# A change to a kernel

A Trainium2 kernel in raw Bass. Each change is traced through the code before it is run; then its result is given, and at the end why.

## The inputs

From the reference program:

~~~python
kernel_name = 'mk_xattn_seq_d1_seqx_r2_56a0f2'
~~~

The reference program's inputs, by name, type and shape:

~~~text
x: float32 [16, 256, 512]
ctx_1024: float32 [16, 256, 512]
L0_xattn_Wk: float32 [512, 512]
L0_xattn_bk: float32 [512]
L0_xattn_Wv: float32 [512, 512]
L0_xattn_bv: float32 [512]
L0_xattn_Wo: float32 [512, 512]
L0_xattn_bo: float32 [512]
L0_xattn_gammas: float32 [16, 1, 1]
L0_xattn_ln1_w: float32 [512]
L0_xattn_ln1_b: float32 [512]
L0_xattn_W1: float32 [2048, 512]
L0_xattn_b1: float32 [2048]
L0_xattn_W2: float32 [512, 2048]
L0_xattn_b2: float32 [512]
L0_xattn_ln2_w: float32 [512]
L0_xattn_ln2_b: float32 [512]
~~~

## The kernel

This version passes the check below. Parts that the changes do not touch are left out, as marked.

~~~python
from contextlib import ExitStack
import concourse.bass as bass
from concourse import mybir
F32 = mybir.dt.float32
F32R = mybir.dt.float32r
I32 = mybir.dt.int32
ALU = mybir.AluOpType
ACT = mybir.ActivationFunctionType
P = 128
NEG = -1e32
EPS_LN = 1e-5
TE_MIN = 1e-5
R_TINY = 1e-30
def build(nc, x_rows, x_t, ctx_t, wk, bk, wv, bv, wo, bo, gammas, ln1_w, ln1_b,
          w1, b1, w2, b2, ln2_w, ln2_b, out):
    B, S, D = x_rows.shape
    H = gammas.shape[0]
    F = b1.shape[1] * P
    DK = D // H
    KT = D // P
    RT = S // P
    NQ = D // P
    HQ = P // DK
    FT = F // P
    SCALE = 1.0 / float(DK) ** 0.5
    assert RT == 2 and HQ == 4 and NQ == 4 and S == 256 and FT == 16 and B % 2 == 0 and B >= 8
    R = P // HQ
    NB = S // R
    WIDTH = [R * (b + 1) for b in range(NB)]
    ORDER = [b for n in range(NB // 2) for b in (NB // 2 + n, NB // 2 - 1 - n)]
    W_AT = {b: sum(WIDTH[a] + 1 for a in ORDER[:n]) for n, b in enumerate(ORDER)}
    QW = sum(WIDTH) + NB
    PAIR = QW // (NB // 2)
    SLOT = {b: b - NB // 2 if b >= NB // 2 else NB - 1 - b for b in range(NB)}
    S_GROUPS = ((7, 2, 0), (6, 4), (5, 3, 1))
    NS = len(S_GROUPS)
    P_AT = {b: P * b if b < NB // 2 else P * (NB // 2) + S * (b - NB // 2) for b in range(NB)}
    PW = P_AT[NB - 1] + S
# ... lines 39 to 42 left out
    zi_out = nc.dram_tensor("zi_out", (NQ, P, NB), F32, kind="Internal").ap()
# ... lines 44 to 46 left out
    with ExitStack() as whole:
        def sem(name):
            return whole.enter_context(nc.semaphore(name))
        def tensor(name, shape, dt=F32, stack=whole):
            return stack.enter_context(nc.sbuf_tensor(name, shape, dt))
        bank = [whole.enter_context(nc.psum_tensor(f"bank{i}", [P, 512], F32)) for i in range(8)]
        s_bank, pt_bank, av_bank, pj_bank, h_bank, y_bank = bank[0:2], bank[2], bank[3], bank[4], bank[5], bank[6:8]
        with ExitStack() as loaded:
            wk_raw, wv_raw, wo_raw = (tensor(n, [P, KT, D], F32, loaded) for n in ("wk_raw", "wv_raw", "wo_raw"))
            xc_raw = tensor("xc_raw", [P, KT, 2, S], F32, loaded)
            ring_raw = tensor("ring_raw", [P, 8, 2, 512], F32, loaded)
# ... lines 58 to 69 stand in the diff
        mask = tensor("mask", [P, S])
        dist = tensor("dist", [P, S])
# ... lines 72 to 78 stand in the diff
        pt_sb = tensor("pt_sb", [P, 3, P * NB // 2])
        v_sb = tensor("v_sb", [P, 2, RT, D])
        zi_row = tensor("zi_row", [P, 2, R * NB])
        cc_sb = tensor("cc_sb", [P, 2, S])
        cc_hi = tensor("cc_hi", [P, NQ, S], F32R)
        cc_lo = tensor("cc_lo", [P, NQ, S], F32R)
        u_sb = tensor("u_sb", [P, RT, D])
        h_sb = tensor("h_sb", [P, 2, S])
        bo_bc, l1w_bc, l1b_bc, l2w_bc, l2b_bc = (
            tensor(n, [P, D]) for n in ("bo_bc", "l1w_bc", "l1b_bc", "l2w_bc", "l2b_bc"))
        bk_col, bv_col, b2_col, nb2_col = (tensor(n, [P, KT]) for n in ("bk_col", "bv_col", "b2_col", "nb2_col"))
# ... lines 90 to 92 left out
        m1, nm1, zi, gz, m2, nm2, z2 = (tensor(n, [P, NQ, NB]) for n in ("m1", "nm1", "zi", "gz", "m2", "nm2", "z2"))
# ... lines 94 to 123 left out
        ahead_ok = sem("ahead_ok")
        ahead_out = [sem(f"ahead_out{n}") for n in range(2)]
# ... lines 126 to 131 stand in the diff
        nm1_ok = sem("nm1_ok")
        e1_ok = sem("e1_ok")
# ... lines 134 to 184 left out
        TURN_BANKS = ((h_bank, pj_bank), (pj_bank, h_bank))
        def made(i):
            return RT * sum(b not in AHEAD for b in range(i))
        def three_passes(dst, a_hi, a_lo, b_hi, b_lo, start, stop):
# ... lines 189 to 194 stand in the diff
        def over_batches(first, step, final):
# ... lines 196 to 206 left out
        RING_AT = {pair: n for n, pair in enumerate(RING)}
# ... lines 208 to 214 left out
        def _(sp):
# ... lines 216 to 263 left out
            sp.dma_start(bk_col[:], bk).then_inc(bk_in, 16)
# ... lines 265 to 381 left out
        def _(pe):
            def queries_keys(i, c):
                on = slice(P * c, P * c + P)
                if i == 0 and c == 0:
                    for n in range(2):
                        pe.wait_ge(xc_lo_ok, n + 1)
                        for k in range(KT):
                            mm = three_passes(pj_bank[:, S * n:S * n + S], wk_hi[:, k, on], wk_lo[:, k, on],
                                              xc_hi[:, k, n], xc_lo[:, k, n], k == 0, k == KT - 1)
                else:
                    if c == 0:
                        pe.wait_ge(xc_lo_ok, 2 * i + 2)
                    for k in range(KT):
                        hi, lo = (part[:, k].rearrange("p n s -> p (n s)") for part in (xc_hi, xc_lo))
                        mm = three_passes(pj_bank[:], wk_hi[:, k, on], wk_lo[:, k, on], hi, lo,
                                          k == 0, k == KT - 1)
                mm.then_inc(qk_mm, 1)
            def values(i, t, to=pj_bank):
                if i == 0 and t == 0:
                    pe.wait_ge(w_lo_ok, 1)
                at = slice(P * t, P * t + P)
                for k in range(KT):
                    mm = three_passes(to[:], xc_hi[:, k, 1, at], xc_lo[:, k, 1, at], wv_hi[:, k], wv_lo[:, k],
                                      k == 0, k == KT - 1)
                mm.then_inc(v_mm, 1)
            def values_ahead(k, t):
# ... lines 408 to 413 left out
                at = slice(P * t, P * t + P)
                for m in range(KT):
                    mm = nc.tensor.matmul((h_bank, y_bank[0])[t][:], ahead_c[k % 2][:, m, at], ahead_w[:, m],
                                          start=m == 0, stop=m == KT - 1)
                mm.then_inc(ahead_mm, 1)
            def project_rows(i, t, to=pj_bank):
# ... lines 420 to 422 left out
                at = slice(P * t, P * t + P)
                for k in range(KT):
# ... lines 425 to 438 stand in the diff
                                              qk_sb[on, c % 2, 0, R * b:R * b + R],
                                              qk_sb[on, c % 2, 1, S - WIDTH[b]:S], start=True, stop=True,
                                              skip_group_check=True)
                    at += WIDTH[b]
                mm.then_inc(s_mm, 1)
            def transposes(i, c, n):
                pe.wait_ge(p_ok, 16 * i + HQ * c + (2, 4, 4)[n])
                if not (i == 0 and c == 0 and n == 0):
                    pe.wait_ge(pt_ok, 12 * i + 3 * c + n)
                for m in range(NB // 2):
                    at = (P_AT[m], P_AT[m + NB // 2] + P, P_AT[m + NB // 2])[n]
                    mm = nc.tensor.transpose(pt_bank[:, P * m:P * m + P], p_sb[:, at:at + P], ident[:])
                mm.then_inc(pt_mm, 1)
            def attend(i, c):
# ... lines 453 to 460 left out
                upper = pt_sb[:, 0:2].rearrange("p n (b h r) -> p (n b) h r", h=HQ, r=R)
                lower = pt_sb[:, 2].rearrange("p (b h r) -> p b h r", h=HQ, r=R)
                for part in range(2):
                    for h in range(HQ):
                        feat = DK * (HQ * c + h)
                        on = slice(DK * h, DK * h + DK)
                        lhs = v_sb[:, i % 2, 1 - part, feat:feat + DK]
                        if part == 0:
                            nc.tensor.matmul(av_bank[on, 0:S], lhs, upper[:, :, h],
                                             start=True, stop=False, skip_group_check=True)
                        else:
                            mm = nc.tensor.matmul(av_bank[on, P:S], lhs, lower[:, :, h],
                                                  start=False, stop=True, skip_group_check=True)
                mm.then_inc(av_mm, 1)
            def turn_rows(i, half):
                to = TURN_BANKS[i == B - 1][half]
                if half == 0:
                    pe.wait_ge(x1_ok, RT * i + RT)
# ... lines 479 to 485 stand in the diff
                                                 rows[:, i % 2, t, P * (2 * half + k):P * (2 * half + k) + P], ident[:])
                mm.then_inc(xt_mm, 1)
            def hidden(i, p):
# ... lines 489 to 501 left out
                for r in range(2):
                    for k in range(KT):
                        hi, lo = (w[:, P * k:P * k + P] for w in pair_weights(i, p, 0, r))
                        mm = three_passes(h_bank[:, S * r:S * r + S], hi, lo, xt_hi[:, k], xt_lo[:, k],
                                          k == 0, k == KT - 1)
                mm.then_inc(h_mm, 1)
            def add_hidden(i, p):
                g = NP * i + p
                pe.wait_ge(h_lo_ok, g + 1)
                at = RING_AT.get((i, p))
                if at is None:
                    pe.wait_ge(spare_in[p][1], 16)
                elif g >= 2:
                    pe.wait_ge(w2_in[at % 2], 16 * (at // 2))
                def add(p, r, t):
                    f = 2 * p + r
                    if f == 0 and i > 0:
                        pe.wait_ge(y_ok, RT * (i - 1) + t + 1)
                    on = slice(P * t, P * t + P)
                    hi, lo = pair_weights(i, p, 1, r)
                    return three_passes(y_bank[t][:], h_hi[:, p % 2, r, on], h_lo[:, p % 2, r, on], hi, lo,
                                        f == 0, f == FT - 1)
                if g == NP * B - 2:
                    add(p, 0, 0)
                    add(p, 1, 0)
                elif g == NP * B - 1:
                    add(p, 0, 0)
                    add(p, 1, 0).then_inc(y_step, 2)
                    for q in (p - 1, p):
                        add(q, 0, 1)
                        mm = add(q, 1, 1)
                    mm.then_inc(y_step, 1)
                else:
                    for r in range(2):
                        for t in range(RT):
                            mm = add(p, r, t)
                    mm.then_inc(y_step, 1)
            def first():
# ... lines 540 to 552 stand in the diff
                scores(0, 2, 0)
                scores(0, 2, 1)
# ... lines 555 to 561 stand in the diff
                transposes(0, 0, 2)
                attend(0, 0)
# ... lines 564 to 566 left out
                transposes(0, 1, 0)
                scores(0, 3, 2)
# ... lines 569 to 575 stand in the diff
                scores(1, 0, 0)
# ... lines 577 to 583 stand in the diff
                transposes(0, 2, 2)
                attend(0, 2)
                values_ahead(2, 1)
                scores(1, 1, 0)
# ... lines 588 to 594 stand in the diff
                transposes(0, 3, 2)
                pe.wait_ge(v_ok, 2)
                values(1, 0, y_bank[1])
                attend(0, 3)
                scores(1, 2, 0)
                scores(1, 2, 1)
# ... lines 601 to 607 stand in the diff
                transposes(1, 0, 1)
                pe.wait_ge(u_ok, 1)
                queries_keys(1, 3)
# ... lines 611 to 618 left out
                hidden(0, 0)
                transposes(1, 1, 0)
# ... lines 621 to 627 stand in the diff
                attend(1, 1)
            def step(i, now, last, ffn, done, ahead):
# ... lines 630 to 639 left out
                if ffn:
                    add_hidden(i - 2, 1)
                if now:
                    scores(i, 0, 2)
                if last:
# ... lines 645 to 651 stand in the diff
                if last:
# ... lines 653 to 663 stand in the diff
                    transposes(i - 1, 3, 0)
                if ffn:
# ... lines 666 to 670 left out
                if ffn:
                    add_hidden(i - 2, 3)
                if now:
                    scores(i, 1, 2)
                if last:
# ... lines 676 to 682 stand in the diff
                if last:
                    attend(i - 1, 3)
                if ffn:
# ... lines 686 to 692 stand in the diff
                    transposes(i, 0, 0)
                if ffn:
# ... lines 695 to 701 left out
                if ffn:
                    add_hidden(i - 2, 5)
                if now:
                    scores(i, 2, 2)
                    transposes(i, 0, 2)
# ... lines 707 to 713 stand in the diff
                if now:
# ... lines 715 to 721 left out
                if ffn:
                    add_hidden(i - 2, 6)
# ... lines 724 to 730 left out
                if ffn:
                    add_hidden(i - 2, 7)
                if now:
                    transposes(i, 1, 2)
                if last:
# ... lines 736 to 750 stand in the diff
                hidden(ffn, 2)
                transposes(last, 2, 0)
                add_hidden(ffn, 1)
# ... lines 754 to 756 left out
                add_hidden(ffn, 2)
# ... lines 758 to 760 left out
                add_hidden(ffn, 3)
                transposes(last, 3, 1)
                hidden(ffn, 5)
                transposes(last, 3, 2)
# ... lines 765 to 771 stand in the diff
                add_hidden(ffn, 5)
# ... lines 773 to 776 left out
                add_hidden(ffn, 6)
                hidden(last, 0)
                add_hidden(ffn, 7)
                hidden(last, 1)
                add_hidden(last, 0)
            pe.wait_ge(wk_lo_ok, 1)
            queries_keys(0, 0)
            over_batches(first, step, final)
        @block.scalar
        def _(act):
# ... lines 787 to 790 left out
            def qk_copy(i, c):
                act.wait_ge(qk_mm, NQ * i + c + 1)
                if c >= 2:
# ... lines 794 to 799 stand in the diff
                act.wait_ge(v_mm, made(i) + t + 1)
                if t == 0 and i >= 2:
# ... lines 802 to 808 left out
            def first_exp(i, c):
                act.wait_ge(nm1_ok, NQ * i + c + 1)
                if NQ * i + c >= 2:
                    act.wait_ge(p_ok, HQ * (NQ * i + c - 1))
                for b in ORDER:
                    at = slice(W_AT[b], W_AT[b] + WIDTH[b] + 1)
                    e = nc.scalar.activation(w_sb[:, c % 2, at], s_sb[:, c % 2, at], ACT.Exp, scale=SCALE,
                                             bias=nm1[:, c, b:b + 1])
                e.then_inc(e1_ok, 1)
            def effect(i, c):
                act.wait_ge(r_ok, NQ * i + c + 1)
                nc.scalar.activation(w_sb[:, c % 2], w_sb[:, c % 2], ACT.Ln, bias=tiny[:]).then_inc(log_ok, 1)
# ... lines 821 to 824 left out
            def second_exp(i, c, half):
                if half == 0:
                    act.wait_ge(nm2_ok, NQ * i + c + 1)
                if c >= 1 or i > 0:
                    act.wait_ge(pt_mm, 12 * i + 3 * (c - 1) + (1 if half == 0 else 3))
                for b in range(NB // 2 * half, NB // 2 * half + NB // 2):
                    at = P_AT[b] + (P if b < NB // 2 else S) - WIDTH[b]
                    e = nc.scalar.activation(p_sb[:, at:at + WIDTH[b]],
                                             w_sb[:, c % 2, W_AT[b]:W_AT[b] + WIDTH[b]], ACT.Exp, scale=SCALE,
                                             bias=nm2[:, c, b:b + 1], accum_out=z2[:, c, b:b + 1])
                    if b % 2 == 1:
                        e.then_inc(p_ok, 1)
# ... lines 837 to 849 left out
            def concat_high(i, c):
                act.wait_ge(cc_ok, NQ * i + c + 1)
                if c == 0 and i > 0:
                    act.wait_ge(wo_mm, RT * i)
                nc.scalar.activation(cc_hi[:, c], cc_sb[:, c % 2], ACT.Identity,
                                     bias=bv_col[:, c:c + 1]).then_inc(cc_hi_ok, 1)
            def deviation1(i):
# ... lines 857 to 859 left out
                nc.scalar.activation(rstd1[:], mv1[:, :, 1], ACT.Ln, bias=eps[:]).then_inc(ve1_ok, 1)
                act.wait_ge(ve1_ok, i + 1)
                nc.scalar.activation(rstd1[:], rstd1[:], ACT.Exp, scale=-0.5).then_inc(rstd1_ok, 1)
            def last_deviation(t):
                act.wait_ge(mv2_ok, RT * (B - 1) + t + 1)
                act.wait_ge(out_ok, RT * (B - 1))
                nc.scalar.activation(rstd2[:, t:t + 1], mv2[:, t, 1:2], ACT.Ln, bias=eps[:]).then_inc(ve2_ok, 1)
                act.wait_ge(ve2_ok, B + t)
                nc.scalar.activation(rstd2[:, t:t + 1], rstd2[:, t:t + 1], ACT.Exp, scale=-0.5).then_inc(rstd2_ok, 1)
            def deviation2(i):
# ... lines 870 to 872 left out
                nc.scalar.activation(rstd2[:], mv2[:, :, 1], ACT.Ln, bias=eps[:]).then_inc(ve2_ok, 1)
                act.wait_ge(ve2_ok, i + 1)
                nc.scalar.activation(rstd2[:], rstd2[:], ACT.Exp, scale=-0.5).then_inc(rstd2_ok, 1)
            def rows_high(i, half):
# ... lines 877 to 882 left out
                for k in (2 * half, 2 * half + 1):
                    nc.scalar.activation(xt_hi[:, k], of[:, S * (k % 2):S * (k % 2) + S], ACT.Identity,
                                         bias=nb2_col[:, k:k + 1]).then_inc(xt_hi_ok, 1)
# ... lines 886 to 891 left out
            def relu(i, p):
# ... lines 893 to 898 left out
                for r in range(2):
                    e = nc.scalar.activation(h_sb[:, r], h_bank[:, S * r:S * r + S], ACT.Relu,
                                             bias=b1_col[:, 2 * p + r:2 * p + r + 1])
# ... lines 902 to 911 left out
            def first():
# ... lines 913 to 995 left out
                concat_high(1, 0)
# ... lines 997 to 1002 left out
                second_exp(1, 2, 0)
                second_exp(1, 2, 1)
                concat_high(1, 1)
            def step(i, now, last, ffn, done, ahead):
# ... lines 1007 to 1018 left out
                if last:
                    second_exp(i - 1, 3, 0)
                if ffn:
                    features(i - 2, 3)
                if last:
# ... lines 1024 to 1033 stand in the diff
                    effect(i, 0)
                if ffn:
# ... lines 1036 to 1042 left out
                if last:
                    concat_high(i - 1, 3)
                if now:
                    second_exp(i, 0, 0)
                if ffn:
                    features(i - 2, 5)
                if now:
                    second_exp(i, 0, 1)
# ... lines 1051 to 1059 left out
                if now:
# ... lines 1061 to 1063 left out
                    second_exp(i, 1, 0)
                if ffn:
                    features(i - 2, 7)
                if now:
                    second_exp(i, 1, 1)
                if last:
                    rows_high(i - 1, 0)
                if now:
                    turned(i, 1, 0)
                    concat_high(i, 0)
# ... lines 1074 to 1078 left out
                if ahead:
# ... lines 1080 to 1085 left out
                if now:
# ... lines 1087 to 1097 stand in the diff
                if now:
                    concat_high(i, 1)
                if ahead and i + 1 not in AHEAD:
                    value_rows(i + 1, 0)
            def final():
# ... lines 1103 to 1109 left out
                second_exp(last, 3, 0)
                second_exp(last, 3, 1)
                deviation2(B - 3)
                features(ffn, 4)
                concat_high(last, 2)
# ... lines 1115 to 1118 left out
                concat_high(last, 3)
# ... lines 1120 to 1126 left out
            with nc.allow_non_contiguous_dma(reason="short vectors, once"):
                for h in range(HQ):
                    act.dma_start(g_in[R * h:R * h + R, :],
                                  gammas.rearrange("(c h) -> h c", h=HQ)[h].partition_broadcast(R)).then_inc(gam_in, 16)
# ... lines 1131 to 1145 left out
        def _(dve):
            def weight_low(n, lo, hi, raw):
                dve.wait_ge(w_hi_ok, n)
                nc.vector.tensor_tensor(lo[:], raw[:], hi[:].bitcast(F32), ALU.subtract).then_inc(w_lo_ok, 1)
            def key_weight_low(n, cols):
                dve.wait_ge(wk_hi_ok, n + 1)
                nc.vector.tensor_tensor(wk_lo[:, :, cols], wk_raw[:, :, cols], wk_hi[:, :, cols].bitcast(F32),
                                        ALU.subtract).then_inc(wk_lo_ok, 1)
            def inputs_low(i):
                for n in range(2):
                    dve.wait_ge(xc_hi_ok, 2 * i + n + 1)
                    nc.vector.tensor_tensor(xc_lo[:, :, n], xc_raw[:, :, n], xc_hi[:, :, n].bitcast(F32),
                                            ALU.subtract).then_inc(xc_lo_ok, 1)
            key_weight_low(0, slice(0, P))
            inputs_low(0)
            dve.wait_ge(gam_in, 16 * HQ)
# ... lines 1162 to 1167 left out
            then(nc.vector.scalar_tensor_tensor(minus_abs, g_in[:], -1.0, g_in[:], ALU.mult, ALU.min))
            dve.wait_ge(gam_act, 1)
            then(nc.vector.tensor_scalar(two_y, y, 2.0, None, ALU.add))
            then(nc.vector.reciprocal(inv, two_y))
            then(nc.vector.tensor_tensor(z, y, inv, ALU.mult))
            then(nc.vector.tensor_tensor(zz, z, z, ALU.mult))
            then(nc.vector.tensor_scalar(acc, zz, 1.0 / 15, None, ALU.mult))
            for n in range(13, 1, -2):
                then(nc.vector.scalar_tensor_tensor(acc, acc, 1.0 / n, zz, ALU.add, ALU.mult))
            then(nc.vector.scalar_tensor_tensor(acc, acc, 1.0, z, ALU.add, ALU.mult))
            then(nc.vector.tensor_scalar(acc, acc, 2.0, None, ALU.mult))
            then(nc.vector.scalar_tensor_tensor(sp, g_in[:], 0.0, acc, ALU.max, ALU.add))
            then(nc.vector.tensor_tensor(gamma2[:], sp, sp, ALU.mult))
            dve.wait_ge(const_ok, MASKS)
            def split_low(at):
                n = SPLIT[at] % 4
                dve.wait_ge(ffw_hi_ok, at + 1)
                nc.vector.tensor_tensor(w_ring[:, n::4, 1], ring_raw[:, n::4, 1], w_ring[:, n::4, 0].bitcast(F32),
                                        ALU.subtract).then_inc(ffw_lo_ok, 1)
            def mask_scores(i, c, g):
                n = NS * c + g
                dve.wait_ge(s_mm, NS * NQ * i + n + 1)
                at = 0
                for b in S_GROUPS[g]:
                    m = nc.vector.tensor_tensor_reduce(
                        out=s_sb[:, c % 2, W_AT[b] + 1:W_AT[b] + 1 + WIDTH[b]], in0=s_bank[n % 2][:, at:at + WIDTH[b]],
                        in1=mask[:, 0:WIDTH[b]], scale=1.0, scalar=NEG, op0=ALU.add, op1=ALU.max,
                        accum_out=m1[:, c, b:b + 1])
                    at += WIDTH[b]
                m.then_inc(s_ok, 1)
# ... lines 1198 to 1203 stand in the diff
                                             ALU.mult, ALU.add).then_inc(scan_ok, 1)
                dve.wait_ge(scan_ok, NQ * i + c + 1)
                top = WIDTH[NB // 2]
                nc.vector.reciprocal(zi[:, c, 0:NB // 2], w_sb[:, c % 2, top:QW:PAIR + R])
# ... lines 1208 to 1213 stand in the diff
                    r = nc.vector.scalar_tensor_tensor(w, w, gz[:, c, SLOT[b]:SLOT[b] + 1], dist[:, 0:WIDTH[b]],
                                                       ALU.mult, ALU.mult)
                r.then_inc(r_ok, 1)
            def decayed_scores(i, c):
# ... lines 1218 to 1220 left out
                for b in ORDER:
                    w = w_sb[:, c % 2, W_AT[b]:W_AT[b] + WIDTH[b]]
                    r = nc.vector.tensor_tensor_reduce(
                        out=w, in0=w, in1=s_sb[:, c % 2, W_AT[b] + 1:W_AT[b] + 1 + WIDTH[b]], scale=1.0, scalar=NEG,
                        op0=ALU.mult, op1=ALU.max, accum_out=m2[:, c, b:b + 1])
                r.then_inc(s2_ok, 1)
                dve.wait_ge(s2_ok, NQ * i + c + 1)
                nc.vector.tensor_scalar(nm2[:, c], m2[:, c], -SCALE, None, ALU.mult).then_inc(nm2_ok, 1)
            def totals(i, c):
                dve.wait_ge(p_ok, 16 * i + HQ * c + HQ)
                nc.vector.reciprocal(z2[:, c], z2[:, c]).then_inc(zi2_ok, 1)
            def concat(i, c):
# ... lines 1233 to 1238 left out
                nc.vector.tensor_tensor(cc_sb[:, c % 2].rearrange("p (b r) -> p b r", r=R),
                                        av_bank[:, 0:S].rearrange("p (b r) -> p b r", r=R),
                                        zi_row[:, c % 2].rearrange("p (r b) -> p b r", b=NB), ALU.mult).then_inc(cc_ok, 1)
            def concat_low(i, c):
                dve.wait_ge(cc_hi_ok, NQ * i + c + 1)
                nc.vector.scalar_tensor_tensor(cc_lo[:, c], cc_sb[:, c % 2], bv_col[:, c:c + 1],
                                               cc_hi[:, c].bitcast(F32), ALU.add, ALU.subtract).then_inc(cc_lo_ok, 1)
            def residual(i, t, of=pj_bank):
                dve.wait_ge(xb_ok, i + 1)
                dve.wait_ge(wo_mm, RT * i + t + 1)
                nc.vector.tensor_tensor(u_sb[:, t], of[:], u_sb[:, t], ALU.add).then_inc(u_ok, 1)
# ... lines 1250 to 1256 left out
            def weigh1(i):
                for t in range(RT):
                    dve.wait_ge(mv1_ok, RT * i + t + 1)
                    nc.vector.scalar_tensor_tensor(u_sb[:, t], u_sb[:, t], mv1[:, t, 0:1], l1w_bc[:],
                                                   ALU.subtract, ALU.mult).then_inc(scaled1_ok, 1)
            def shift1(i):
# ... lines 1263 to 1267 left out
                for t in range(RT):
                    dve.wait_ge(scaled1_ok, RT * i + t + 1)
                    nc.vector.scalar_tensor_tensor(rows[:, i % 2, t], u_sb[:, t], rstd1[:, t:t + 1], l1b_bc[:],
                                                   ALU.mult, ALU.add).then_inc(x1_ok, 1)
            def rows_low(i, half):
                dve.wait_ge(xt_hi_ok, KT * i + 2 * half + 2)
                of = TURN_BANKS[i == B - 1][half]
                for k in (2 * half, 2 * half + 1):
                    nc.vector.scalar_tensor_tensor(xt_lo[:, k], of[:, S * (k % 2):S * (k % 2) + S],
                                                   nb2_col[:, k:k + 1], xt_hi[:, k].bitcast(F32),
                                                   ALU.add, ALU.subtract).then_inc(xt_lo_ok, 1)
            def hidden_low(i, p):
                dve.wait_ge(h_hi_ok, NP * i + p + 1)
                nc.vector.tensor_tensor(h_lo[:, p % 2], h_sb[:], h_hi[:, p % 2].bitcast(F32),
                                        ALU.subtract).then_inc(h_lo_ok, 1)
            def add_rows(i):
                dve.wait_ge(y_step, NP * i + NP)
                for t in range(RT):
                    nc.vector.tensor_tensor(rows[:, i % 2, t], y_bank[t][:], rows[:, i % 2, t], ALU.add).then_inc(y_ok, 1)
# ... lines 1287 to 1293 left out
            def finish_rows(i):
                for t in range(RT):
                    dve.wait_ge(mv2_ok, RT * i + t + 1)
                    nc.vector.scalar_tensor_tensor(rows[:, i % 2, t], rows[:, i % 2, t], mv2[:, t, 0:1], l2w_bc[:],
                                                   ALU.subtract, ALU.mult).then_inc(scaled2_ok, 1)
                dve.wait_ge(rstd2_ok, i + 1)
                for t in range(RT):
                    dve.wait_ge(scaled2_ok, RT * i + t + 1)
                    nc.vector.scalar_tensor_tensor(rows[:, i % 2, t], rows[:, i % 2, t], rstd2[:, t:t + 1], l2b_bc[:],
                                                   ALU.mult, ALU.add).then_inc(out_ok, 1)
# ... lines 1304 to 1306 left out
            def masks(i, c):
                for g in range(NS):
                    mask_scores(i, c, g)
            def first():
                masks(0, 0)
# ... lines 1312 to 1327 stand in the diff
                concat(0, 0)
                decayed_scores(0, 2)
# ... lines 1330 to 1335 stand in the diff
                concat(0, 1)
                decayed_scores(0, 3)
# ... lines 1338 to 1343 stand in the diff
                concat(0, 2)
# ... lines 1345 to 1350 stand in the diff
                masks(1, 2)
# ... lines 1352 to 1357 left out
                decayed_scores(1, 1)
# ... lines 1359 to 1364 stand in the diff
                mask_scores(1, 3, 1)
# ... lines 1366 to 1368 left out
                mask_scores(1, 3, 2)
# ... lines 1370 to 1375 stand in the diff
                if last:
# ... lines 1377 to 1387 left out
                    hidden_low(i - 2, 2)
                if done:
# ... lines 1390 to 1395 stand in the diff
                    hidden_low(i - 2, 3)
# ... lines 1397 to 1408 left out
                if now:
# ... lines 1410 to 1418 stand in the diff
                    totals(i, 0)
# ... lines 1420 to 1432 left out
                if last:
                    weigh1(i - 1)
# ... lines 1435 to 1440 stand in the diff
                if now:
# ... lines 1442 to 1452 left out
                if ahead:
# ... lines 1454 to 1458 left out
                if last:
# ... lines 1460 to 1465 stand in the diff
                    concat(i, 1)
# ... lines 1467 to 1493 left out
            def last_rows():
                i = B - 1
                r = rows[:, i % 2]
                for t in range(RT):
                    dve.wait_ge(y_step, NP * i + NP + t)
                    nc.vector.tensor_tensor(r[:, t], y_bank[t][:], r[:, t], ALU.add).then_inc(y_ok, 1)
# ... lines 1500 to 1504 left out
                    nc.vector.scalar_tensor_tensor(r[:, t], r[:, t], mv2[:, t, 0:1], l2w_bc[:],
                                                   ALU.subtract, ALU.mult).then_inc(scaled2_ok, 1)
                    dve.wait_ge(rstd2_ok, i + t + 1)
                    dve.wait_ge(scaled2_ok, RT * i + t + 1)
                    nc.vector.scalar_tensor_tensor(r[:, t], r[:, t], rstd2[:, t:t + 1], l2b_bc[:],
                                                   ALU.mult, ALU.add).then_inc(out_ok, 1)
# ... lines 1511 to 1513 left out
        def _(pool):
# ... lines 1515 to 1524 left out
            for t, value in ((mask, 0.0), (ident, 0.0), (tiny, R_TINY), (eps, EPS_LN), (carry, 1.0), (p_sb, 0.0)):
                then(nc.gpsimd.memset(t[:], value))
            inputs_high(0)
            for h in range(HQ):
                on = slice(R * h, R * h + R)
                then(nc.gpsimd.affine_select(out=mask[on, 0:R], in_=mask[on, 0:R], compare_op=ALU.is_ge, fill=NEG,
                                             base=1 - R, pattern=[[1, R]], channel_multiplier=1))
            assert made[0] == MASKS
            for at, by in ((0, PAIR), (WIDTH[NB // 2] + 1, PAIR + R)):
                assert [W_AT[b] for b in ORDER[at > 0::2]] == [at + by * n for n in range(NB // 2)]
                then(nc.gpsimd.memset(s_sb[:, :, at:QW:by], NEG))
                then(nc.gpsimd.memset(carry[:, at:QW:by], 0.0))
            assert made[0] == STARTS
            for h in range(HQ):
                then(nc.gpsimd.iota(iota_i[R * h:R * h + R], pattern=[[1, S]], base=1 - R, channel_multiplier=1))
            then(nc.gpsimd.tensor_copy(dist[:], iota_i))
            assert made[0] == DISTS
# ... lines 1542 to 1547 stand in the diff
                nc.gpsimd.tensor_copy(w_ring[:, n::4, 0], ring_raw[:, n::4, 1]).then_inc(ffw_hi_ok, 1)
            pool.wait_ge(col_in, 16 * COLS)
            nc.gpsimd.tensor_scalar(nb2_col[:], b2_col[:], -1.0, None, ALU.mult).then_inc(const_ok, 1)
# ... lines 1551 to 1557 left out
            def add_bias(i):
                pool.wait_ge(xrow_in, 16 * i + 16)
                nc.gpsimd.tensor_tensor(u_sb[:], u_sb[:], bo_bc[:].unsqueeze(1).broadcast_to([P, RT, D]),
                                        ALU.add).then_inc(xb_ok, 1)
            def first():
                for at in range(4):
                    split_high(at)
                for n in range(2 * NQ):
# ... lines 1566 to 1570 left out
                    if n == 4:
                        pool.wait_ge(s_mm, NS * (NQ + 1))
                        pool.wait_ge(cons_in, 16 * 6)
                        pool.wait_ge(const_ok, CONSTS + 1)
                        nc.gpsimd.tensor_tensor(l1b_bc[:], l1b_bc[:], b2_bc, ALU.add).then_inc(col_ok, 1)
# ... lines 1576 to 1578 left out
            def step(i, now, last, ffn, done, ahead):
# ... lines 1580 to 1596 left out
def kernel(**inputs):
# ... lines 1598 to 1602 left out
    B, S, D = x.shape
# ... lines 1604 to 1625 left out
~~~

## The check

Each version is built for the chip and then run in the instruction-level simulator with its race detector on. The run must end, and the outputs must be finite and agree with the reference within bounds. A version can fail by a data race, a semaphore race, a deadlock, NaN or inf, wrong values, a read of memory that it has not written, or a refusal by the build. The simulator fills memory that was never written with NaN and refuses most reads of bytes that still belong to an earlier tile.

## Change 1, to the kernel above

~~~diff
--- before.py
+++ after.py
@@ -58,12 +58,15 @@
             ahead_w = tensor("ahead_w", [P, KT, D], F32, loaded)
             ahead_c = [tensor(f"ahead_c{n}", [P, KT, S], F32, loaded) for n in range(2)]
             ahead_v = [tensor(f"ahead_v{n}", [P, RT, D], F32, loaded) for n in range(2)]
+            qk_sb = tensor("qk_sb", [P, 2, 2, S], F32, loaded)
         wk_lo, wv_lo, wo_lo = (tensor(n, [P, KT, D], F32R) for n in ("wk_lo", "wv_lo", "wo_lo"))
         xc_lo = tensor("xc_lo", [P, KT, 2, S], F32R)
         w_ring = tensor("w_ring", [P, 8, 2, 512], F32R)
         rows = tensor("rows", [P, 2, RT, D])
         h_hi, h_lo = (tensor(n, [P, 2, 2, S], F32R) for n in ("h_hi", "h_lo"))
         xt_hi, xt_lo = (tensor(n, [P, KT, S], F32R) for n in ("xt_hi", "xt_lo"))
+        k_parts = tensor("k_parts", [P, 2, 2, S], F32R)
+        k_hi, k_lo = k_parts[:, 0, 0], k_parts[:, 0, 1]
         ident = tensor("ident", [P, P])
         tiny = tensor("tiny", [P, 1])
         eps = tensor("eps", [P, 1])
@@ -72,7 +75,7 @@
         carry = tensor("carry", [P, QW])
         wk_hi, wv_hi, wo_hi = (tensor(n, [P, KT, D], F32R) for n in ("wk_hi", "wv_hi", "wo_hi"))
         xc_hi = tensor("xc_hi", [P, KT, 2, S], F32R)
-        qk_sb = tensor("qk_sb", [P, 2, 2, S])
+        q_hi, q_lo = (tensor(n, [P, NB, HQ, R], F32R) for n in ("q_hi", "q_lo"))
         s_sb = tensor("s_sb", [P, 2, QW])
         w_sb = tensor("w_sb", [P, 2, QW])
         p_sb = tensor("p_sb", [P, PW])
@@ -126,6 +129,8 @@
         v_in = sem("v_in")
         wo_mm = sem("wo_mm")
         qk_ok = sem("qk_ok")
+        qk_lo_ok = sem("qk_lo_ok")
+        zeros_ok = sem("zeros_ok")
         v_ok = sem("v_ok")
         s_mm = sem("s_mm")
         s_ok = sem("s_ok")
@@ -189,6 +194,7 @@
             nc.tensor.matmul(dst, a_hi, b_hi, start=start, stop=False)
             nc.tensor.matmul(dst, a_hi, b_lo, start=False, stop=False)
             return nc.tensor.matmul(dst, a_lo, b_hi, start=False, stop=stop)
+        PLAIN = 2 * NQ + 1
         ZI_ACT = NQ + 2
         def zi_load_from(i, c):
             return zi_out[c].rearrange("(h r) b -> h (r b)", h=HQ).unsqueeze(1).broadcast_to([HQ, R, R * NB])
@@ -425,14 +431,25 @@
                     mm = three_passes(to[:], cc_hi[:, k, at], cc_lo[:, k, at], wo_hi[:, k], wo_lo[:, k],
                                       k == 0, k == KT - 1)
                 mm.then_inc(wo_mm, 1)
+            def copied(n):
+                if n < PLAIN:
+                    pe.wait_ge(qk_ok, n + 1)
+                else:
+                    pe.wait_ge(qk_lo_ok, n - PLAIN + 1)
             def scores(i, c, g):
                 if g == 0:
-                    pe.wait_ge(qk_ok, NQ * i + c + 1)
+                    copied(NQ * i + c)
                 n = NS * c + g
                 if n >= 2 or i > 0:
                     pe.wait_ge(s_ok, NS * NQ * i + n - 1)
                 at = 0
                 for b in S_GROUPS[g]:
+                    if NQ * i + c >= PLAIN:
+                        q_parts = [q[:, b].rearrange("p h r -> p (h r)") for q in (q_hi, q_lo)]
+                        k_parts = [k[:, S - WIDTH[b]:S] for k in (k_hi, k_lo)]
+                        mm = three_passes(s_bank[n % 2][:, at:at + WIDTH[b]], *q_parts, *k_parts, True, True)
+                        at += WIDTH[b]
+                        continue
                     for h in range(HQ):
                         on = slice(DK * h, DK * h + DK)
                         mm = nc.tensor.matmul(s_bank[n % 2][on, at:at + WIDTH[b]],
@@ -479,7 +496,7 @@
                 if to is h_bank and i > 0:
                     pe.wait_ge(h_ok, NP * i)
                 elif i + 1 < B:
-                    pe.wait_ge(qk_ok, NQ * (i + 1) + 4)
+                    copied(NQ * (i + 1) + 3)
                 for k in (0, 1):
                     for t in range(RT):
                         mm = nc.tensor.transpose(to[:, S * k + P * t:S * k + P * t + P],
@@ -540,13 +557,13 @@
                 scores(0, 0, 0)
                 scores(0, 0, 1)
                 scores(0, 0, 2)
-                pe.wait_ge(qk_ok, 1)
+                copied(0)
                 pe.wait_ge(wk_lo_ok, 2)
                 queries_keys(0, 1)
                 scores(0, 1, 0)
                 scores(0, 1, 1)
                 scores(0, 1, 2)
-                pe.wait_ge(qk_ok, 2)
+                copied(1)
                 queries_keys(0, 2)
                 values(0, 0, y_bank[0])
                 values(0, 1, y_bank[1])
@@ -555,7 +572,7 @@
                 pe.wait_ge(const_ok, CONSTS)
                 transposes(0, 0, 0)
                 scores(0, 2, 2)
-                pe.wait_ge(qk_ok, 3)
+                copied(2)
                 queries_keys(0, 3)
                 transposes(0, 0, 1)
                 values_ahead(0, 0)
@@ -569,7 +586,7 @@
                 transposes(0, 1, 1)
                 values_ahead(1, 0)
                 transposes(0, 1, 2)
-                pe.wait_ge(qk_ok, 4)
+                copied(3)
                 queries_keys(1, 0)
                 attend(0, 1)
                 values_ahead(1, 1)
@@ -577,7 +594,7 @@
                 scores(1, 0, 1)
                 transposes(0, 2, 0)
                 scores(1, 0, 2)
-                pe.wait_ge(qk_ok, 5)
+                copied(4)
                 queries_keys(1, 1)
                 transposes(0, 2, 1)
                 values_ahead(2, 0)
@@ -588,7 +605,7 @@
                 scores(1, 1, 1)
                 transposes(0, 3, 0)
                 scores(1, 1, 2)
-                pe.wait_ge(qk_ok, 6)
+                copied(5)
                 queries_keys(1, 2)
                 transposes(0, 3, 1)
                 values_ahead(3, 0)
@@ -601,7 +618,7 @@
                 transposes(1, 0, 0)
                 scores(1, 2, 2)
                 values_ahead(3, 1)
-                pe.wait_ge(qk_ok, 7)
+                copied(6)
                 pe.wait_ge(v_ok, 3)
                 project_rows(0, 0)
                 project_rows(0, 1, y_bank[1])
@@ -621,7 +638,7 @@
                 scores(1, 3, 2)
                 hidden(0, 1)
                 transposes(1, 1, 1)
-                pe.wait_ge(qk_ok, 8)
+                copied(7)
                 queries_keys(2, 0)
                 transposes(1, 1, 2)
                 add_hidden(0, 0)
@@ -645,7 +662,7 @@
                     transposes(i - 1, 2, 2)
                 if now:
                     if i in AHEAD:
-                        pe.wait_ge(qk_ok, NQ * i + 1)
+                        copied(NQ * i + 0)
                     else:
                         pe.wait_ge(v_ok, made(i) + 1)
                     queries_keys(i, 1)
@@ -653,11 +670,10 @@
                     attend(i - 1, 2)
                 if ffn:
                     hidden(i - 2, 3)
+                    add_hidden(i - 2, 2)
                 if now and i not in AHEAD:
-                    pe.wait_ge(qk_ok, NQ * i + 2)
+                    copied(NQ * i + 1)
                     values(i, 1)
-                if ffn:
-                    add_hidden(i - 2, 2)
                 if now:
                     scores(i, 1, 0)
                 if last:
@@ -676,7 +692,7 @@
                     transposes(i - 1, 3, 2)
                 if now:
                     if i in AHEAD:
-                        pe.wait_ge(qk_ok, NQ * i + 2)
+                        copied(NQ * i + 1)
                     else:
                         pe.wait_ge(v_ok, made(i) + 2)
                     queries_keys(i, 2)
@@ -686,7 +702,7 @@
                     hidden(i - 2, 5)
                     add_hidden(i - 2, 4)
                 if last:
-                    pe.wait_ge(qk_ok, min(NQ * i + 3, NQ * B))
+                    copied(min(NQ * i + 2, NQ * B - 1))
                     project_rows(i - 1, 0)
                 if now:
                     scores(i, 2, 0)
@@ -707,7 +723,7 @@
                     if last:
                         pe.wait_ge(u_ok, RT * i)
                     else:
-                        pe.wait_ge(qk_ok, NQ * i + 3)
+                        copied(NQ * i + 2)
                     queries_keys(i, 3)
                 if ffn:
                     hidden(i - 2, 7)
@@ -736,15 +752,14 @@
                     hidden(i - 1, 0)
                 if now:
                     attend(i, 1)
+                if ahead:
+                    copied(NQ * i + 3)
+                    queries_keys(i + 1, 0)
                 if last:
                     hidden(i - 1, 1)
-                if ahead:
-                    pe.wait_ge(qk_ok, NQ * i + 4)
-                    queries_keys(i + 1, 0)
-                if last:
                     add_hidden(i - 1, 0)
                 if ahead and i + 1 not in AHEAD:
-                    pe.wait_ge(qk_ok, NQ * i + 5)
+                    copied(NQ * i + 4)
                     values(i + 1, 0)
             def final():
                 last, ffn = B - 1, B - 2
@@ -765,7 +780,7 @@
                 add_hidden(ffn, 4)
                 attend(last, 3)
                 hidden(ffn, 6)
-                pe.wait_ge(qk_ok, NQ * B)
+                copied(NQ * B - 1)
                 project_rows(last, 0)
                 pe.wait_ge(pt_ok, 12 * B)
                 project_rows(last, 1, pt_bank)
@@ -794,6 +809,18 @@
                     act.wait_ge(s_mm, NS * (NQ * i + c - 1))
                 elif i > 0:
                     act.wait_ge(s_mm, NS * (NQ * (i - 1) + c + 3))
+                n = NQ * i + c
+                if n >= PLAIN:
+                    act.wait_ge(s_mm, NS * n)
+                    if n == PLAIN:
+                        act.wait_ge(zeros_ok, 2)
+                    for h in range(HQ):
+                        on = slice(DK * h, DK * h + DK)
+                        nc.scalar.activation(q_hi[on, :, h], pj_bank[on, 0:S].rearrange("p (b r) -> p b r", r=R),
+                                             ACT.Identity, bias=bk_col[on, c:c + 1])
+                    nc.scalar.activation(k_hi, pj_bank[:, S:2 * S],
+                                         ACT.Identity, bias=bk_col[:, c:c + 1]).then_inc(qk_ok, 1)
+                    return
                 nc.scalar.activation(qk_sb[:, c % 2], pj_bank[:].rearrange("p (n s) -> p n s", n=2),
                                      ACT.Identity, bias=bk_col[:, c:c + 1]).then_inc(qk_ok, 1)
             def value_rows(i, t, of=pj_bank):
@@ -1024,10 +1051,10 @@
                     second_exp(i - 1, 3, 1)
                 if done:
                     deviation2(i - 3)
+                if last:
+                    concat_high(i - 1, 2)
                 if now and i not in AHEAD:
                     value_rows(i, 1)
-                if last:
-                    concat_high(i - 1, 2)
                 if last:
                     turned(i - 1, 3, 0)
                 if now:
@@ -1087,11 +1114,10 @@
                     first_exp(i, 3)
                 if now and not ahead:
                     features(i - 1, 1)
-                if now:
-                    second_exp(i, 2, 0)
                 if ahead:
                     qk_copy(i + 1, 0)
                 if now:
+                    second_exp(i, 2, 0)
                     second_exp(i, 2, 1)
                 if last and (ahead or not now):
                     features(i - 1, 1)
@@ -1198,6 +1224,19 @@
                 if g == NS - 1:
                     dve.wait_ge(s_ok, NS * (NQ * i + c + 1))
                     nc.vector.tensor_scalar(nm1[:, c], m1[:, c], -SCALE, None, ALU.mult).then_inc(nm1_ok, 1)
+            def qk_low(i, c):
+                n = NQ * i + c
+                if n >= PLAIN:
+                    dve.wait_ge(qk_ok, n + 1)
+                    for h in range(HQ):
+                        on = slice(DK * h, DK * h + DK)
+                        nc.vector.scalar_tensor_tensor(q_lo[on, :, h],
+                                                       pj_bank[on, 0:S].rearrange("p (b r) -> p b r", r=R),
+                                                       bk_col[on, c:c + 1], q_hi[on, :, h].bitcast(F32),
+                                                       ALU.add, ALU.subtract)
+                    nc.vector.scalar_tensor_tensor(k_lo, pj_bank[:, S:2 * S], bk_col[:, c:c + 1],
+                                                   k_hi.bitcast(F32),
+                                                   ALU.add, ALU.subtract).then_inc(qk_lo_ok, 1)
             def running_sums(i, c):
                 dve.wait_ge(e1_ok, NQ * i + c + 1)
                 nc.vector.tensor_tensor_scan(w_sb[:, c % 2], carry[:], w_sb[:, c % 2], 0.0,
@@ -1208,6 +1247,7 @@
                 nc.vector.reciprocal(zi[:, c, NB // 2:NB], w_sb[:, c % 2, PAIR - 1:QW:PAIR]).then_inc(zi_ok, 1)
                 dve.wait_ge(zi_ok, NQ * i + c + 1)
                 nc.vector.tensor_scalar(gz[:, c], zi[:, c], gamma2[:, c:c + 1], None, ALU.mult).then_inc(gz_ok, 1)
+            def weighed_sums(i, c):
                 dve.wait_ge(gz_ok, NQ * i + c + 1)
                 for b in ORDER:
                     w = w_sb[:, c % 2, W_AT[b]:W_AT[b] + WIDTH[b]]
@@ -1312,16 +1352,19 @@
                 key_weight_low(1, slice(P, D))
                 dve.wait_ge(const_ok, DISTS)
                 running_sums(0, 0)
+                weighed_sums(0, 0)
                 splits(0)
                 masks(0, 1)
                 weight_low(1, wv_lo, wv_hi, wv_raw)
                 decayed_scores(0, 0)
                 running_sums(0, 1)
+                weighed_sums(0, 1)
                 splits(1)
                 totals(0, 0)
                 masks(0, 2)
                 decayed_scores(0, 1)
                 running_sums(0, 2)
+                weighed_sums(0, 2)
                 splits(2)
                 totals(0, 1)
                 masks(0, 3)
@@ -1330,6 +1373,7 @@
                 inputs_low(1)
                 concat_low(0, 0)
                 running_sums(0, 3)
+                weighed_sums(0, 3)
                 splits(3)
                 totals(0, 2)
                 masks(1, 0)
@@ -1338,6 +1382,7 @@
                 concat_low(0, 1)
                 weight_low(2, wo_lo, wo_hi, wo_raw)
                 running_sums(1, 0)
+                weighed_sums(1, 0)
                 splits(4)
                 totals(0, 3)
                 masks(1, 1)
@@ -1345,6 +1390,7 @@
                 decayed_scores(1, 0)
                 concat_low(0, 2)
                 running_sums(1, 1)
+                weighed_sums(1, 1)
                 concat(0, 3)
                 concat_low(0, 3)
                 totals(1, 0)
@@ -1359,6 +1405,7 @@
                 rows_low(0, 0)
                 rows_low(0, 1)
                 running_sums(1, 2)
+                weighed_sums(1, 2)
                 splits(6)
                 totals(1, 1)
                 mask_scores(1, 3, 0)
@@ -1370,6 +1417,7 @@
                 decayed_scores(1, 2)
                 concat_low(1, 0)
                 running_sums(1, 3)
+                weighed_sums(1, 3)
                 concat(1, 1)
                 concat_low(1, 1)
             def step(i, now, last, ffn, done, ahead):
@@ -1390,6 +1438,8 @@
                     moments2(i - 3)
                 if now:
                     running_sums(i, 0)
+                    qk_low(i, 1)
+                    weighed_sums(i, 0)
                 if last:
                     concat(i - 1, 2)
                 if ffn:
@@ -1410,9 +1460,13 @@
                     mask_scores(i, 1, 2)
                 if last:
                     concat(i - 1, 3)
+                if now:
+                    running_sums(i, 1)
+                if last:
                     concat_low(i - 1, 3)
                 if now:
-                    running_sums(i, 1)
+                    qk_low(i, 2)
+                    weighed_sums(i, 1)
                 if ffn:
                     hidden_low(i - 2, 5)
                 if now:
@@ -1435,6 +1489,8 @@
                     shift1(i - 1)
                 if now:
                     running_sums(i, 2)
+                    qk_low(i, 3)
+                    weighed_sums(i, 2)
                     concat(i, 0)
                 if ffn:
                     hidden_low(i - 2, 7)
@@ -1460,6 +1516,10 @@
                     hidden_low(i - 1, 0)
                 if now:
                     running_sums(i, 3)
+                if ahead:
+                    qk_low(i + 1, 0)
+                if now:
+                    weighed_sums(i, 3)
                 if now and not ahead:
                     hidden_low(i - 1, 1)
                 if now:
@@ -1542,6 +1602,9 @@
             then(nc.gpsimd.affine_select(out=ident[:], in_=ident[:], compare_op=ALU.not_equal, fill=1.0, base=0,
                                          pattern=[[-1, P]], channel_multiplier=1))
             assert made[0] == CONSTS
+            for q in (q_hi, q_lo):
+                nc.gpsimd.tensor_scalar(q[:].rearrange("p b h r -> p (b h r)"), carry[:, 0:NB * P], 0.0, None,
+                                        ALU.mult).then_inc(zeros_ok, 1)
             def split_high(at):
                 n = SPLIT[at] % 4
                 pool.wait_ge(raw_in[n], 32 * (at // 4 + 1))
~~~

### Trace

1. The hunks in order.
 - `qk_sb` moves into the `loaded` stack. `k_parts`, `k_hi`, `k_lo`, `q_hi` and `q_lo` are new.
 - New semaphores `qk_lo_ok` and `zeros_ok`; `PLAIN = 2 * NQ + 1` = 9.
 - PE: `copied(n)` replaces waits on `qk_ok`. `scores` gains a three-pass path for n >= 9. `add_hidden(i - 2, 2)` and `queries_keys(i + 1, 0)` move earlier.
 - Scalar: `qk_copy` gains a path for n >= 9. `concat_high(i - 1, 2)` and `qk_copy(i + 1, 0)` move earlier.
 - Vector: `qk_low` is new, and `running_sums` is split from `weighed_sums`.
 - Pool: zeroing of `q_hi` and `q_lo`.

2. Aliasing. `loaded` closes before `wk_lo` is allocated, so the later tensors lie over it. The raw weights are 24576 B, like the `_lo` weights; `xc` is 8192 B and the ring 32768 B on both sides. `ahead_*` is 8192 + 8192 + 8192, and `rows`, `h_*`, `xt_*` are the same 24576. So `qk_sb` (4096 B at 90112) lies exactly under `k_parts` (4096 B). `k_hi` covers `qk_sb[:, 0, 0]`, and `k_lo` covers `qk_sb[:, 0, 1]`.

3. Can `k_hi` overwrite live `qk_sb` data? The last plain chunk is n = 8 (i=2, c=0), in `qk_sb[:, 0]`. Chunk 9 first runs `act.wait_ge(s_mm, NS * n)`, which is 27, reached when all scores of chunks 0 to 8 have completed. The Vector write of `k_lo` follows `dve.wait_ge(qk_ok, n + 1)`, raised after that wait. This closes the overlay.

4. Space, in bytes. Overlay region 94208. Ident, tiny, eps, mask, dist and carry (QW = 1160, 4640 B): 7208, to 101416. High weights 24576, xc_hi 8192, q pair 8192: 142376. s_sb and w_sb 18560: 160936. p_sb 6144 and pt_sb 6144: 173224. v_sb 8192, zi_row 2048, cc_sb 2048, cc_hi/lo 8192, u_sb 4096, h_sb 2048: 199848. Five broadcast rows 10240 and four columns 64: 210152. Seven [P, 4, 8] tensors 896: 211048. The Trainium skill's SBUF page gives about 208 KiB usable. That leaves about 1,700 B for the tensors in the left-out lines 90 to 92 and 94 to 123. The names used there (`b1_col`, `mv1`, `rstd1`, `gamma2`, `g_in`) are short vectors, but the total cannot be formed.

5. Is the zero pattern complete before use? Pool reads `carry[:, 0:NB * P]`, 1024 of 1160 columns, set by `memset` to 1.0 with some 0.0; times 0.0 all give 0. The `carry` writes go through `then`, and other dependent instructions follow them in the same way; the body of `then` is left out. Two increments of `zeros_ok` are awaited at `if n == PLAIN`. Scalar then writes only head blocks, Vector comes after `qk_ok`, and PE after `qk_lo_ok`. Every column of both q tensors is written before PE reads it.

6. Values. `q[:, b]` is [P, 4, 32], merged to 128 stationary columns h*32 + r. Partition p is non-zero only in its own head's block, so output row h*32 + r sums head h alone. That is the old layout with `on = DK * h`. Query row is b*R + r in both forms. Keys are `S - WIDTH[b]:S`, unchanged. The three passes omit only lo times lo, like the other products.

7. PSUM groups. A score bank holds 256+96+32, 224+160 or 192+128+64 columns: 384 each, inside 512. Each `three_passes(..., True, True)` closes its group before the next opens. The next `start` clears bits and not data, by the Trainium skill's PSUM page, so earlier columns stay. The local `k_parts` in `scores` shadows the tensor but uses `k_hi` and `k_lo` from outside.

8. Does PE overwrite `pj_bank` while Vector still reads it? `copied(n)` for n = 9 asks `qk_lo_ok` 1; for n = 11, 3. `qk_low` runs in order (i,1), (i,2), (i,3), (i+1,0), so the counts match. `values(i, 1)` waits copied 4i+1, `values(i + 1, 0)` 4i+4, project 4i+2, and `queries_keys(i + 1, 0)` 4i+3. Non-AHEAD `queries_keys(i, 1)` and `(i, 2)` wait on `v_ok`, reached only after the values that waited. `queries_keys(i, 3)` waits `u_ok` RT*i after the projection. `turn_rows` into `pj_bank` waits 4(i+1)+3 for i + 1 < B. All printed writers are covered; Vector's own read follows Scalar's.

9. WAR on the single-buffered q and k: chunk n waits for all scores through n-1. n = 10 waits s_mm 30. On PE, `scores(i, 0, 2)` precedes `queries_keys(i, 1)`, `scores(i, 1, 2)` precedes `(i, 2)`, and `scores(i, 2, 2)` precedes `(i, 3)`. The line of `scores(i, 3, 2)` is left out, between line 715 and `attend(i, 1)` or later.

10. Deadlock at (i,1)? `qk_low(i, 1)` stands before `concat(i - 1, 2)`. The copy must precede `value_rows(i, 1)`, because `values` waits for it, so on Scalar it lies in 1007 to 1018 or earlier, ahead of `concat_high(i - 1, 2)`. `add_hidden(i - 2, 2)` now precedes `values`; it needs `hidden_low(i - 2, 2)`, which stands before `running_sums(i, 0)`. No ring forms here.

11. At (i,2): `concat_low(i - 1, 3)` needs only `concat(i - 1, 3)`, earlier on Vector, and then `concat_high`. `running_sums(i, 1)` moving ahead of it adds a wait on `first_exp(i, 1)`, whose line is left out; no printed line makes a ring.

12. At (i,3): `concat(i, 0)` follows `qk_low(i, 3)`, and Scalar's `concat_high(i, 0)` waits for it. The Scalar copy of (i,3) therefore has to stand before `concat_high(i, 0)`. Its line is left out, possibly 1061 to 1063, so this cannot be settled.

13. At (i+1,0): `qk_low` precedes `weighed_sums(i, 3)`. The Scalar copy was moved ahead of `second_exp(i, 2, 0)`. On PE, `queries_keys(i + 1, 0)` was moved ahead of `hidden(i - 1, 1)`, whose features come later on Scalar. The printed orders agree.

14. Operands. In `q_lo` the inputs are one PSUM tensor and one SBUF tensor with a pointer scalar in the same quadrant: legal. Pool touches only SBUF. The final increment on `k_hi` or `k_lo` stands for the four earlier instructions; the Trainium skill calls the Scalar and Vector queues strict FIFO.

15. Weighing: no printed line shows a fault. The riskiest new access is the overlay of `k_hi` on `qk_sb[:, 0]`, closed by `act.wait_ge(s_mm, NS * n)`. What remains is the margin of about 1,700 B and the left-out position of `qk_copy(i, 3)`. The forecast is that the version passes.

Verdict before the run: it passes the check (chance of passing: 77 in 100).

### Result

The version passed the check. It also gave the right result on a Trainium2 chip.

## Why change 1 passed

A near version read memory that it had not written, or went out of bounds:

~~~text
RuntimeError: Attempt to read data for psum tensor bank0 (id: 1) accessed memory that's partially uninitialized
~~~

From that version to this one (the hunks that bear on the fault; 14 others are left out):

~~~diff
--- before.py
+++ after.py
@@ -442,15 +445,16 @@
                 at = 0
                 for b in S_GROUPS[g]:
-                    if NQ * i + c < PLAIN:
-                        parts = ((qk_sb, qk_sb),)
-                    else:
-                        parts = ((qk_hi, qk_hi), (qk_hi, qk_lo), (qk_lo, qk_hi))
-                    for m, (q, k) in enumerate(parts):
-                        for h in range(HQ):
-                            on = slice(DK * h, DK * h + DK)
-                            mm = nc.tensor.matmul(s_bank[n % 2][0:R, at:at + WIDTH[b]],
-                                                  q[0:R, c % 2, 0, R * b:R * b + R],
-                                                  k[0:R, c % 2, 1, S - WIDTH[b]:S],
-                                                  start=m == 0, stop=m == len(parts) - 1, skip_group_check=True)
+                    if NQ * i + c >= PLAIN:
+                        q_parts = [q[:, b].rearrange("p h r -> p (h r)") for q in (q_hi, q_lo)]
+                        k_parts = [k[:, S - WIDTH[b]:S] for k in (k_hi, k_lo)]
+                        mm = three_passes(s_bank[n % 2][:, at:at + WIDTH[b]], *q_parts, *k_parts, True, True)
+                        at += WIDTH[b]
+                        continue
+                    for h in range(HQ):
+                        on = slice(DK * h, DK * h + DK)
+                        mm = nc.tensor.matmul(s_bank[n % 2][on, at:at + WIDTH[b]],
+                                              qk_sb[on, c % 2, 0, R * b:R * b + R],
+                                              qk_sb[on, c % 2, 1, S - WIDTH[b]:S], start=True, stop=True,
+                                              skip_group_check=True)
                     at += WIDTH[b]
                 mm.then_inc(s_mm, 1)
~~~

The riskiest place is which PSUM partitions the score matmuls write. `mask_scores` reads `s_bank[n % 2][:, at:at + WIDTH[b]]`, all 128 partitions, so every head's 32 rows must be written first.

For n >= 9 the stationary operand is `q[:, b].rearrange("p h r -> p (h r)")`, 4 × 32 = 128 columns. `three_passes(s_bank[n % 2][:, at:at + WIDTH[b]], ...)` therefore fills every row. The Pool zeros and the per-head `q_hi[on, :, h]` writes keep head h's rows to head h. Plain chunks write `s_bank[n % 2][on, ...]` for four heads, which also covers 128 rows.

The near version wrote `s_bank[n % 2][0:R, ...]` from `q[0:R, ...]` in each of the four turns over `h`. Only partitions 0 to 31 were written, four times over, and the other 96 never were. Its message names `bank0`, which is `s_bank[0]`, "partially uninitialized". The reader is likely `mask_scores(0, 0, 0)`, since the fault already stands in the plain path; the message names no instruction. The deciding rule, that a read of unwritten PSUM is refused, comes from the check and the message. The 14 other hunks are not printed, and their separate effect is not run.

The trace in hindsight. The forecast was right. Steps 6 and 7 decided it: 128 stationary columns give rows h*32 + r for every head, and each group fills 384 columns. Neither step set this against the `[:, ...]` read in `mask_scores`, so the near version's risk was closed only implicitly. The overlay at 90112 and the counts 27 and 30 recount correctly. Steps 4, 9, 10, 11 and 12 rested partly on left-out lines. The pass settles their doubts for this build: it fits in SBUF, and the unseen place of `qk_copy(i, 3)` makes no ring. The chip result was right too.

To carry over. When a matmul's output slice or stationary column count changes, compare the partitions it writes with those its PSUM reader takes. A head loop that does not use its own head's slice leaves the remaining rows unwritten.
